# A change to a kernel

A Trainium2 kernel in raw Bass. Each change is traced through the code before it is run; then its result is given, and at the end why.

## The inputs

The reference program's inputs, by name, type and shape:

~~~text
L0_attn_x: float32 [8, 512, 128]
L0_attn_W_dq: float32 [64, 128]
L0_attn_W_uq: float32 [128, 64]
L0_attn_W_dkv: float32 [64, 128]
L0_attn_W_uk: float32 [128, 64]
L0_attn_W_uv: float32 [128, 64]
L0_attn_W_o: float32 [128, 128]
L0_ffn_wf: float32 [128, 128]
L0_ffn_uf: float32 [128, 128]
L0_ffn_bf: float32 [128]
L0_ffn_wi: float32 [128, 128]
L0_ffn_ui: float32 [128, 128]
L0_ffn_bi: float32 [128]
L0_ffn_wc: float32 [128, 128]
L0_ffn_uc: float32 [128, 128]
L0_ffn_bc: float32 [128]
L0_ffn_wo: float32 [128, 128]
L0_ffn_uo: float32 [128, 128]
L0_ffn_bo: float32 [128]
L0_ffn_in_c: float32 [128]
L0_c: float32 [8, 128]
L0_wmod: float32 [128, 768]
~~~

## The kernel

This version passes the check below. Parts that the changes do not touch are left out, as marked.

~~~python
from contextlib import ExitStack
import numpy as np
import concourse.bass as bass
from concourse import mybir
B, T, C = 8, 512, 128
NH, HS, KVL = 16, 8, 64
NT = T // 128
HG = 4
NG = NH // HG
PARTS = 3
PAIRS = ((0, 0), (0, 1), (0, 2), (1, 0), (1, 1), (2, 0))
STACK = len(PAIRS) * HS
MAX_ROW = 2 * STACK
A_ITEMS = 10
RUNS = ((0, 3, 0), (3, 2, 1), (5, 1, 2))
LOADS = 16 * 12
B_ITEMS = 5
HV = HS + 1
SET = 32 // HV
SETS = -(-NG // SET)
V_AT = HV * (SET - 1)
YT = 2
NY = NT // YT
LEAD = 2
M_AT = (2, 3, 2, 2)
SCALE = float(HS) ** -0.5
EPS = 1e-5
MASKED = -1.0e30
LOWEST = -3.0e38
# ... lines 30 to 32 left out
WIDTH = dict(W_uk=KVL, W_uv=KVL, wmod=6 * C, cT=B, bf=1, bi=1, bc=1, in_c=1)
def build(nc, x, w64, w128, bo, sel, scratch, out):
    f32, bf16 = mybir.dt.float32, mybir.dt.bfloat16
    ALU, ACT, AX = mybir.AluOpType, mybir.ActivationFunctionType, mybir.AxisListType
# ... lines 37 to 41 left out
    with ExitStack() as ctx:
        def sb(name, shape, dt=f32):
            return ctx.enter_context(nc.sbuf_tensor(name, shape, dt))
        def ps(name, shape):
            return ctx.enter_context(nc.psum_tensor(name, shape, f32))
        def sem(name):
            return ctx.enter_context(nc.semaphore(name))
        W64 = sb("W64", [KVL, 3 * C])
        W = sb("W", [128, w128_cols])
# ... lines 51 to 56 left out
        AT = sb("AT", [128, C])
        VE = sb("VE", [KVL, C])
        KE = sb("KE", [KVL, C])
        WQ = sb("WQ", [128, C])
        WK = sb("WK", [128, C])
        WV = sb("WV", [128, C])
# ... lines 63 to 71 left out
        X = sb("X", [128, B, NT, C])
        ZX = sb("ZX", [128, B, NT, C])
        stat = sb("stat", [128, 2, NT, 6])
        mv = sb("mv", [128, 2, NT, 2])
        varp = sb("varp", [128, 2, NT])
        rstd = sb("rstd", [128, 2, NT])
        xn = sb("xn", [128, 2, NT, C])
        hT = sb("hT", [128, T])
        h2T = sb("h2T", [128, T])
        parts = sb("parts", [128, 2, PARTS, T], bf16)
        rest = sb("rest", [128, 2, T])
        Qs = [sb(f"Qs{i}", [128, NH // 2, T], bf16) for i in range(2)]
        Ks = [sb(f"Ks{i}", [128, NH, T], bf16) for i in range(2)]
# ... lines 85 to 89 left out
        P = [sb(f"P{i}", [128, 10, T]) for i in range(2)]
        zt = [P[0][:, i, :].rearrange("p (t c) -> p t c", t=NT) for i in range(B)]
        Y = [sb(f"Y{i}", [128, SETS, T]) for i in range(2)]
        rden = sb("rden", [128, NT, HG, NG])
        y = sb("y", [128, NT, C])
        gf = sb("gf", [128, T])
        gi = sb("gi", [128, T])
        gg = sb("gg", [128, T])
        sT = sb("sT", [128, T])
        psA = ps("psA", [128, 2, 512])
        psB = ps("psB", [128, 4, 512])
        psY = ps("psY", [128, 512])
        psM = ps("psM", [128, 512])
        names = """gate_made centred w64_in w128_in bo_in consts setup_mm setup_v th_done silu_done mod_made state_set mod_done gate_done
            stat_done rstd_done xn_done var_done h_turned h_copied q_made q_hi q_rest q_mid q_lo k_made k_hi k_rest
            k_mid k_lo v_made v_copied stacks_in a_ready a_reduced nm_done n_part nr_done n_ready
            m_turned m_copied q_zero ks0_zero ks1_zero va_zero gcol_done sel_in w_a w_mod w_rest b_ready exp_done  pv_done y_copied y_turned r_done y_scaled
            ga_done x1_done h2_turned h2_copied f_made i_made g_made f_act i_act g_act u_done v_done s_done
            z_made z_copied cu_made cu_done zsum_done tanh_done zgate_pool zgate_done odd_ready even_ready out_done""".split()
        S = {k: sem(k) for k in names}
        x_in = [sem(f"x_in{b}") for b in range(B)]
        part_out = [[sem(f"{name}{p}_out") for p in range(PARTS)] for name in "qk"]
        S["stat2_done"], S["rstd2_done"], S["xn2_done"], S["var2_done"] = (
            sem("stat2_done"), sem("rstd2_done"), sem("xn2_done"), sem("var2_done"))
        block = ctx.enter_context(nc.Block())
        def wait(e, name, value):
            if isinstance(value, int) and value <= 0:
                return
            e.wait_ge(S[name], value)
        def key_at(h):
            return (h % 2) * (NH // 2) + h // 2
        def w(name):
            return W[:, at[name][0]:at[name][1]]
        W_dq, W_uqT, W_dkv = (W64[:, i * C:(i + 1) * C] for i in range(3))
        def on_of(s):
            return dict(pre=0 <= s + 2 < B, v=0 <= s + 1 < B, b=0 <= s < B, post=0 <= s - 1 < B,
                        post2=0 <= s - 2 < B,
                        a=[0 <= NG * s + k + LEAD < NG * B for k in range(NG)],
                        m=[0 <= NG * s + k + 1 < NG * B for k in range(NG)])
        def slots(e, job):
            for s in range(-1, B + 2):
                job(s, s % 2, on_of(s))
        def misc_users(s, on):
            order = []
            if isinstance(s, int) and s == -2:
                return [(("h", 0), "h_copied", 1)]
            def use(stage, kind, i, copied, count):
                if stage:
                    order.append(((kind, i), copied, count))
            use(on["m"][0], "m", 0, "m_copied", 4 * s + 2)
            use(on["post2"], "z", 0, "z_copied", s - 1)
            use(on["v"], "v", 0, "v_copied", s + 2)
            use(on["post"], "y", 0, "y_scaled", NY * (s - 1) + 1)
            use(on["post"], "y", 1, "y_scaled", NY * (s - 1) + 2)
            use(on["m"][1], "m", 1, "m_copied", 4 * s + 3)
            use(on["pre"], "h", 0, "h_copied", s + 3)
            use(on["pre"], "q", 0, "q_rest", s + 3)
            use(on["m"][2], "m", 2, "m_copied", 4 * s + 4)
            use(on["pre"], "k", 0, "k_rest", s + 3)
            use(on["post"], "h2", 0, "h2_copied", s)
            use(on["post"], "f", 0, "f_act", s)
            use(on["m"][3], "m", 3, "m_copied", 4 * s + 5)
            use(on["post"], "i", 0, "i_act", s)
            use(on["post"], "g", 0, "g_act", s)
            return order
        LAST_BANKS = {
            B: {("y", t): (psB[:, t, :], ("exp_done", B_ITEMS * NG * B)) for t in range(NY)},
            B + 1: {("z", 0): (psB[:, 0, :], ("y_scaled", NY * B))},
        }
        LAST_BANKS[B][("f", 0)] = (psA[:, 0, :], ("a_reduced", A_ITEMS * NG * B))
        LAST_BANKS[B][("i", 0)] = (psA[:, 1, :], ("a_reduced", A_ITEMS * NG * B))
        LAST_BANKS[B][("g", 0)] = (psY[:, :], ("y_copied", SETS * B))
        LAST_BANKS[B][("h2", 0)] = (psM[:, :], ("z_copied", B - 1))
        def bank_of(s, kind, i=0):
            if isinstance(s, int) and (kind, i) in LAST_BANKS.get(s, {}):
                return LAST_BANKS[s][kind, i][0]
            return psM[:, :]
        def misc_free(e, s, on, job):
            if isinstance(s, int) and job in LAST_BANKS.get(s, {}):
# ... lines 169 to 186 left out
        def _(sp):
            def store_parts(s):
                wait(sp, "stacks_in", LOADS * (s + 2))
                for j, name in enumerate("qk"):
                    for p in range(PARTS):
                        wait(sp, name + ("_hi", "_mid", "_lo")[p], s + 3)
                        sp.dma_start(scratch[j, p].rearrange("e d g t -> g (e d) t"), parts[:, j, p])\
                          .then_inc(part_out[j][p], 16)
            def load_stacks(s):
                wait(sp, "b_ready", B_ITEMS * NG * s)
                if s < 1:
                    wait(sp, "q_zero", s + 2)
                    wait(sp, "ks0_zero" if s < 0 else "ks1_zero", 1)
                q_, k_ = Qs[(s + 1) % 2], Ks[(s + 1) % 2]
                for e in range(2):
                    for first, n, part in RUNS:
                        if e == 0:
                            sp.wait_ge(part_out[0][part], 16 * (s + 2))
                        r = STACK * e + HS * first
                        src = scratch[0, part:part + 1, e].rearrange("p d g t -> p d (g t)")
                        sp.dma_start(q_[r:r + HS * n, :, :], src.to_broadcast([n, HS, NH // 2 * T]))\
                          .then_inc(S["stacks_in"], 16)
                for e in range(2):
                    for first, n, part in RUNS:
                        for p in range(n if e == 0 and first == 0 else 0):
                            sp.wait_ge(part_out[1][p], 16 * (s + 2))
                        r = STACK * e + HS * first
                        sp.dma_start(k_[r:r + HS * n, e * NH // 2:(e + 1) * NH // 2, :],
                                     scratch[1, 0:n, e].rearrange("p d g t -> p d (g t)"))\
                          .then_inc(S["stacks_in"], 16)
            sp.dma_start(X[:, 0], x[0].rearrange("(t p) c -> p t c", p=128)).then_inc(x_in[0], 16)
            sp.dma_start(W64[:, :], w64).then_inc(S["w64_in"], 16)
            for b in range(1, 2):
                sp.dma_start(X[:, b], x[b].rearrange("(t p) c -> p t c", p=128)).then_inc(x_in[b], 16)
            sp.dma_start(boR[:, :], bo).then_inc(S["bo_in"], 16)
            store_parts(-2)
            load_stacks(-1)
            for b in range(2, B):
                sp.dma_start(X[:, b], x[b].rearrange("(t p) c -> p t c", p=128)).then_inc(x_in[b], 16)
            def job(s, par, on):
                for k in range(NG):
                    if k == 0 and on["v"] and s >= 0:
                        load_stacks(s)
                    if k == 3 and on["pre"]:
                        store_parts(s)
            slots(sp, job)
            for b in range(B):
                sp.wait_ge(S["odd_ready" if b % 2 else "even_ready"], b // 2 + 1)
                sp.dma_start(out[b].rearrange("(t p) c -> p t c", p=128), X[:, b]).then_inc(S["out_done"], 16)
            sp.wait_ge(S["out_done"], 16 * B)
        @block.gpsimd
        def _(pool):
            def low_part(j, name, s):
                wait(pool, name + "_mid", s + 3)
                pool.tensor_tensor(parts[:, j, 2], rest[:, j], parts[:, j, 1], ALU.subtract)\
                    .then_inc(S[name + "_lo"], 1)
            c = S["consts"]
            pool.memset(ident[:, :], 0.0).then_inc(c, 1)
            pool.memset(identb[:, :], 0.0).then_inc(c, 1)
            pool.memset(causal[:, :], 0.0).then_inc(c, 1)
            pool.memset(causalT[:, :], 0.0).then_inc(c, 1)
            pool.memset(expo[:, :], -0.5).then_inc(c, 1)
            pool.memset(onesR[:, :], 1.0).then_inc(c, 1)
            pool.wait_ge(c, 6)
            for m in (ident, identb):
# ... lines 252 to 257 left out
            pool.memset(Qs[0][:, :, :].bitcast(f32), 0.0).then_inc(S["q_zero"], 1)
            wait(pool, "var_done", 1)
            pool.tensor_tensor(rstd[:, 0], varp[:, 0], expo[:, :], ALU.pow).then_inc(S["rstd_done"], 1)
            pool.memset(Ks[1][:, :, :].bitcast(f32), 0.0).then_inc(S["ks1_zero"], 1)
            low_part(0, "q", -2)
            low_part(1, "k", -2)
            pool.memset(Qs[1][:, :, :].bitcast(f32), 0.0).then_inc(S["q_zero"], 1)
            for i in range(2):
                pool.memset(Va[i][:, :, :, :], 0.0).then_inc(S["va_zero"], 1)
            pool.wait_ge(S["va_zero"], 2)
            for i in range(2):
                pool.memset(Va[i][:, :, 0:NH, V_AT + HS:V_AT + HV], 1.0).then_inc(S["va_zero"], 1)
            def power(j, var, done):
                pool.tensor_tensor(rstd[:, j], varp[:, j], expo[:, :], ALU.pow).then_inc(S[done], 1)
            def centre(b):
                wait(pool, "h_turned", b)
                pool.tensor_tensor(xn[:, 0], X[:, b], mv[:, 0, :, 0:1].to_broadcast([128, NT, C]), ALU.subtract)\
                    .then_inc(S["centred"], 1)
                wait(pool, "rstd_done", b + 1)
                wait(pool, "centred", b)
                pool.tensor_tensor(xn[:, 0], xn[:, 0], rstd[:, 0].unsqueeze(2).to_broadcast([128, NT, C]), ALU.mult)\
                    .then_inc(S["xn_done"], 1)
            def job(s, par, on):
                b = s - 1
                def gated():
                    wait(pool, "gate_done", 4)
                    for t in range(NT):
                        wait(pool, "y_scaled", NY * b + t // YT + 1)
                        pool.tensor_tensor(y[:, t], y[:, t], gate[:, b, 0, :], ALU.mult).then_inc(S["ga_done"], 1)
                        if t:
                            add(t - 1)
                    add(NT - 1)
                def add(t):
                    wait(pool, "ga_done", NT * b + t + 1)
                    pool.tensor_tensor(X[:, b, t], X[:, b, t], y[:, t], ALU.add).then_inc(S["x1_done"], 1)
                for k in range(NG):
                    if k == 0 and on["pre"]:
                        wait(pool, "var_done", s + 3)
                        power(0, None, "rstd_done")
                        centre(s + 2)
                    if k == 1 and on["post"]:
                        gated()
                    if k == 2 and on["post"]:
                        wait(pool, "var2_done", s)
                        power(1, None, "rstd2_done")
                    if k == 2 and on["pre"]:
                        low_part(0, "q", s)
                        low_part(1, "k", s)
            slots(pool, job)
            for b in range(1, B, 2):
                pool.wait_ge(S["tanh_done"], b + 1)
                gb = gate[:, b, 1, :].unsqueeze(1).to_broadcast([128, NT, C])
                pool.tensor_tensor(zt[b], zt[b], gb, ALU.mult).then_inc(S["zgate_pool"], 1)
                pool.wait_ge(S["zgate_pool"], b // 2 + 1)
                pool.tensor_tensor(X[:, b], X[:, b], zt[b], ALU.add).then_inc(S["odd_ready"], 1)
        @block.scalar
        def _(act):
            act.dma_start(W[:, 0:at["wfT"][0]], w128[:, 0:at["wfT"][0]]).then_inc(S["w_a"], 16)
            act.dma_start(W[:, at["wmod"][0]:], w128[:, at["wmod"][0]:]).then_inc(S["w_mod"], 16)
            act.dma_start(W[:, at["wfT"][0]:at["wmod"][0]], w128[:, at["wfT"][0]:at["wmod"][0]])\
               .then_inc(S["w_rest"], 16)
            act.wait_ge(S["w_mod"], 16)
            act.activation(silu_t[:, :], w("cT"), ACT.Tanh, scale=0.5).then_inc(S["th_done"], 1)
            def turned(dst, made, copied, scale, shift, b, count, bank):
                wait(act, made, count)
                wait(act, "mod_done", 4)
                act.activation(dst[:, :], bank, ACT.Identity, bias=modc[:, shift, bass.ds(b, 1)],
                               scale=modc[:, scale, bass.ds(b, 1)]).then_inc(S[copied], 1)
            def high_part(j, name, s, bank=psM[:, :]):
                wait(act, name + "_made", s + 3)
                if s >= -1:
                    for p in range(PARTS):
                        act.wait_ge(part_out[j][p], 16 * (s + 2))
                act.activation(parts[:, j, 0], bank, ACT.Copy).then_inc(S[name + "_hi"], 1)
            def mid_part(j, name, s):
                wait(act, name + "_rest", s + 3)
                act.activation(parts[:, j, 1], rest[:, j], ACT.Copy).then_inc(S[name + "_mid"], 1)
            def gate_act(dst, name, s, bias, scale):
                wait(act, name + "_made", s)
                wait(act, "s_done", s - 1)
                act.activation(dst[:, :], bank_of(s, name), ACT.Tanh, bias=bias, scale=scale)\
                   .then_inc(S[name + "_act"], 1)
            def y_copy(ypar, n, b):
                wait(act, "pv_done", NG * b + min(SET * (n + 1), NG))
                wait(act, "y_turned", NY * (b - 1))
                act.activation(Y[ypar][:, n, :], psY[:, :], ACT.Copy).then_inc(S["y_copied"], 1)
            def job(s, par, on):
                for k in range(NG):
                    for i in range(B_ITEMS):
                        if on["b"]:
                            G = 4 * s + k
                            slot = (k + i) % 2
                            wait(act, "b_ready", B_ITEMS * G + i + 1)
                            if i == 0:
                                wait(act, "pv_done", G - 1)
                            act.activation(P[k % 2][:, 2 * i:2 * i + 2, :], psB[:, 2 * slot:2 * slot + 2, :],
                                           ACT.Exp, scale=SCALE).then_inc(S["exp_done"], 1)
                        if (k, i) == (3, 4) and on["b"]:
                            y_copy(par, 0, s)
                        if (k, i) == (0, 4) and on["post"]:
                            y_copy(1 - par, 1, s - 1)
                        if i == M_AT[k] and on["m"][k]:
                            G, gk = NG * s + k + 1, (k + 1) % NG
                            rows = psM[MAX_ROW:MAX_ROW + PARTS * HG, 0:T // 2].bitcast(bf16)
                            wait(act, "m_turned", G + 1)
                            act.activation(Qs[par if k < NG - 1 else 1 - par]
                                           [MAX_ROW:MAX_ROW + PARTS * HG, 2 * gk:2 * gk + 2, :],
                                           rows.unsqueeze(1).to_broadcast([PARTS * HG, 2, T]), ACT.Copy)\
                               .then_inc(S["m_copied"], 1)
                        if (k, i) == (0, 3) and on["post2"]:
                            wait(act, "z_made", s - 1)
                            act.activation(ZX[:, s - 2], bank_of(s, "z").rearrange("p (t c) -> p t c", t=NT), ACT.Copy)\
                               .then_inc(S["z_copied"], 1)
                        if (k, i) == (0, 4) and on["v"]:
                            wait(act, "v_made", s + 2)
                            wait(act, "pv_done", 4 * s)
                            if s < 1:
                                act.wait_ge(S["va_zero"], 4)
                            act.activation(Va[1 - par][:, :, 0:NH, V_AT:V_AT + HS],
                                           psM[:, :].rearrange("p (t h d) -> p t h d", t=NT, d=HS), ACT.Copy)\
                               .then_inc(S["v_copied"], 1)
                        if (k, i) == (1, 4) and on["pre"]:
                            turned(hT, "h_turned", "h_copied", 1, 0, s + 2, s + 3, psM[:, :])
                        if (k, i) == (2, 0) and on["pre"]:
                            high_part(0, "q", s)
                        if (k, i) == (2, 3) and on["pre"]:
                            mid_part(0, "q", s)
                            high_part(1, "k", s)
                        if (k, i) == (2, 4) and on["pre"]:
                            mid_part(1, "k", s)
                        if (k, i) == (3, 0) and on["post"]:
                            turned(h2T, "h2_turned", "h2_copied", 3, 2, s - 1, s, bank_of(s, "h2"))
                        if (k, i) == (3, 1) and on["post"]:
                            gate_act(gf, "f", s, half_b[:, 0:1], 0.5)
                        if (k, i) == (3, 3) and on["post"]:
                            gate_act(gi, "i", s, half_b[:, 1:2], 0.5)
                        if (k, i) == (3, 4) and on["post"]:
                            gate_act(gg, "g", s, w("bc"), 1.0)
            turned(hT, "h_turned", "h_copied", 1, 0, 0, 1, psM[:, :])
            high_part(0, "q", -2, psB[:, 0, :])
            high_part(1, "k", -2, psB[:, 1, :])
            for n, bank in enumerate((2, 3, 0, 1)):
                act.wait_ge(S["gate_made"], n + 1)
                act.activation(gate[:, 2 * bank:2 * bank + 2],
                               psB[:, bank, :].rearrange("p (b j c) -> p b j c", b=2, j=2), ACT.Copy)\
                   .then_inc(S["gate_done"], 1)
            for i in range(2):
                act.wait_ge(S[f"ks{i}_zero"], 1)
# ... lines 406 to 411 left out
        def _(dve):
            sv = [0]
            def done_setup(ins):
                sv[0] += 1
                ins.then_inc(S["setup_v"], 1)
                return sv[0]
            def norm_stats(j, b, two, tiles=range(NT)):
                if not two and tiles[0] == 0:
                    dve.wait_ge(x_in[b], 16)
                for t in tiles:
                    if two:
                        wait(dve, "x1_done", NT * b + t + 1)
                    last = dve.bn_stats(stat[:, j, t, :], X[:, b, t, :])
                if tiles[-1] == NT - 1:
                    last.then_inc(S[f"stat{two}_done"], 1)
            def norm_mean(j, b, two):
                wait(dve, f"stat{two}_done", 2 * b + 1)
                for t in range(NT):
                    last = dve.bn_aggr(mv[:, j, t, :], stat[:, j, t, :])
                last.then_inc(S[f"stat{two}_done"], 1)
            def norm_var(j, two, count):
                wait(dve, f"stat{two}_done", 2 * count)
                dve.tensor_scalar(varp[:, j], mv[:, j, :, 1], EPS, None, ALU.add).then_inc(S[f"var{two}_done"], 1)
            def norm_apply(j, b, two, tiles=range(NT)):
                wait(dve, f"rstd{two}_done", b + 1)
                for t in tiles:
                    last = dve.tensor_scalar(xn[:, j, t], X[:, b, t, :], mv[:, j, t, 0:1], rstd[:, j, t:t + 1],
                                             ALU.subtract, ALU.mult)
                if tiles[-1] == NT - 1:
                    last.then_inc(S[f"xn{two}_done"], 1)
            def rest_part(j, name, s, bank=psM[:, :]):
                wait(dve, name + "_hi", s + 3)
                dve.tensor_tensor(rest[:, j], bank, parts[:, j, 0], ALU.subtract)\
                   .then_inc(S[name + "_rest"], 1)
            def reduce_item(G, kk, i):
                wait(dve, "a_ready", A_ITEMS * G + i + 1)
                bank = psA[:, i % 2, :].rearrange("p (n c) -> p n c", n=4)
                d = bm[:, kk % 2]
                def diagonal(n, o):
                    return dve.tensor_tensor_reduce(bank[:, n], bank[:, n], causal[:, :], 1.0, LOWEST,
                                                    ALU.add, ALU.max, o)
                if i < 4:
                    dve.tensor_reduce(d[:, i, 3, 0:3], bank[:, 0:3], AX.X, ALU.max)
                    last = diagonal(3, d[:, i, 3, 3:4])
                elif i < 8:
                    o = d[:, i - 4].rearrange("p a b -> p (a b)")
                    dve.tensor_reduce(o[:, 1:3], bank[:, 0:2], AX.X, ALU.max)
                    diagonal(2, o[:, 3:4])
                    last = diagonal(3, o[:, 4:5])
                else:
                    h = 2 * (i - 8)
                    dve.tensor_reduce(d[:, h:h + 2, 2, 0], bank[:, 0:4:2], AX.X, ALU.max)
                    diagonal(1, d[:, h, 2, 1:2])
                    last = diagonal(3, d[:, h + 1, 2, 1:2])
                last.then_inc(S["a_reduced"], 1)
            def finish_max(G, kk):
                wait(dve, "a_reduced", A_ITEMS * (G + 1))
                dve.tensor_reduce(nm[:, kk % 2], bm[:, kk % 2], AX.X, ALU.max, negate=True)\
                   .then_inc(S["nm_done"], 1)
            def part1(G, kk):
                wait(dve, "nm_done", G + 1)
                wait(dve, "m_turned", G - 1)
                dve.tensor_copy(nparts[:, kk % 2, :, 0, :], nm[:, kk % 2].rearrange("p h t -> p t h"))\
                   .then_inc(S["n_part"], 1)
            def part1r(G, kk):
                wait(dve, "n_part", 2 * G + 1)
                dve.tensor_tensor(nr[:, kk % 2], nm[:, kk % 2],
                                  nparts[:, kk % 2, :, 0, :].rearrange("p t h -> p h t"), ALU.subtract)\
                   .then_inc(S["nr_done"], 1)
            def part2(G, kk):
                wait(dve, "nr_done", G + 1)
                dve.tensor_copy(nparts[:, kk % 2, :, 1, :], nr[:, kk % 2].rearrange("p h t -> p t h"))\
                   .then_inc(S["n_part"], 1)
            def part3(G, kk):
                wait(dve, "n_part", 2 * G + 2)
                dve.tensor_tensor(nparts[:, kk % 2, :, 2, :], nr[:, kk % 2].rearrange("p h t -> p t h"),
                                  nparts[:, kk % 2, :, 1, :], ALU.subtract).then_inc(S["n_ready"], 1)
            small = [finish_max, part1, part1r, part2, part3]
            def turned_y(bank):
                tiles = bank.rearrange("p (t n c) -> p t n c", t=YT, n=SETS)
                for m in range(SETS):
                    g = slice(SET * m, min(SET * (m + 1), NG))
                    yield tiles[:, :, m].rearrange("p t (h r) -> p t h r", r=32)[:, :, :, 0:HV * (g.stop - g.start)]\
                        .rearrange("p t h (g d) -> p t h g d", d=HV), g
            def invert_y(n, b, bank):
                wait(dve, "y_turned", NY * b + n + 1)
                for heads, g in turned_y(bank):
                    last = dve.reciprocal(rden[:, YT * n:YT * n + YT, :, g], heads[:, :, :, :, HS])
                last.then_inc(S["r_done"], 1)
            def scale_y(n, b, bank):
                y_ = y[:, :, :].rearrange("p t (g h d) -> p t h g d", g=NG, d=HS)
                wait(dve, "r_done", NY * b + n + 1)
                if n == 0:
                    wait(dve, "x1_done", NT * b)
                for i in range(YT):
                    t = YT * n + i
                    for heads, g in turned_y(bank):
                        last = dve.tensor_tensor(y_[:, t, :, g], heads[:, i, :, :, 0:HS],
                                                 rden[:, t, :, g].unsqueeze(3)
                                                 .to_broadcast([128, HG, g.stop - g.start, HS]), ALU.mult)
                last.then_inc(S["y_scaled"], 1)
            def job(s, par, on):
                for k in range(NG):
                    for i in range(A_ITEMS):
                        def split(n):
                            if on["m"][k]:
                                small[n](4 * s + k + LEAD - 1, k + 1)
                        if i == 0:
                            split(0)
                        if on["a"][k]:
                            reduce_item(4 * s + k + LEAD, k, i)
                        if i < 4:
                            split(i + 1)
                        if (k, i) == (0, 3) and on["post2"]:
                            wait(dve, "g_act", s - 1)
                            wait(dve, "i_act", s - 1)
                            dve.scalar_tensor_tensor(out=gi[:, :], in0=gi[:, :], scalar=1.0, in1=gg[:, :],
                                                     op0=ALU.add, op1=ALU.mult).then_inc(S["v_done"], 1)
                        if (k, i) == (0, 6) and on["post2"]:
                            wait(dve, "v_done", s - 1)
                            wait(dve, "u_done", s - 1)
                            dve.scalar_tensor_tensor(out=sT[:, :], in0=gf[:, :], scalar=0.5, in1=gi[:, :],
                                                     op0=ALU.mult, op1=ALU.add).then_inc(S["s_done"], 1)
                        if on["pre"]:
                            if (k, i) == (2, 3):
                                rest_part(0, "q", s)
                            if (k, i) == (2, 7):
                                rest_part(1, "k", s)
                        if s + 3 < B:
                            if (k, i) in ((3, 5), (3, 6)):
                                norm_stats(0, s + 3, "", range(2 * (i - 5), 2 * (i - 5) + 2))
                            if (k, i) == (3, 7):
                                wait(dve, "centred", s + 2)
                                norm_mean(0, s + 3, "")
                            if (k, i) == (3, 8):
                                norm_var(0, "", s + 4)
                        if on["post"]:
                            if (k, i) in ((1, 1), (1, 5)):
                                invert_y(i // 4, s - 1, bank_of(s, "y", i // 4))
                            if (k, i) in ((1, 1), (1, 5)):
                                scale_y(i // 4, s - 1, bank_of(s, "y", i // 4))
                            if (k, i) == (1, 7):
                                norm_stats(1, s - 1, "2", range(0, 2))
                            if (k, i) == (2, 1):
                                norm_stats(1, s - 1, "2", range(2, NT))
                            if (k, i) == (2, 2):
                                norm_mean(1, s - 1, "2")
                            if (k, i) == (2, 4):
                                norm_var(1, "2", s)
                            if (k, i) in ((2, 6), (2, 8)):
                                norm_apply(1, s - 1, "2", range(i - 6, i - 4))
                        if (k, i) == (3, 5) and on["post"]:
                            wait(dve, "f_act", s)
                            dve.scalar_tensor_tensor(out=gf[:, :], in0=gf[:, :], scalar=1.0, in1=sT[:, :],
                                                     op0=ALU.add, op1=ALU.mult).then_inc(S["u_done"], 1)
            for j in range(2):
                done_setup(dve.memset(bm[:, j], LOWEST))
            zeroed = done_setup(dve.memset(sT[:, :], 0.0))
            dve.memset(Ks[0][:, :, :].bitcast(f32), 0.0).then_inc(S["ks0_zero"], 1)
            norm_stats(0, 0, "")
            norm_mean(0, 0, "")
            norm_var(0, "", 1)
            dve.wait_ge(S["th_done"], 1)
            dve.scalar_tensor_tensor(out=silu[:, :], in0=silu_t[:, :], scalar=1.0, in1=w("cT"),
                                     op0=ALU.add, op1=ALU.mult).then_inc(S["silu_done"], 1)
            dve.wait_ge(S["setup_mm"], 1)
            done_setup(dve.tensor_copy(WQ[:, :], psA[:, 0, 0:C]))
            done_setup(dve.tensor_copy(AT[:, :], psA[:, 1, 0:C]))
            assert done_setup(dve.tensor_copy(VE[:, :], psY[0:KVL, 0:C])) == 6
            norm_apply(0, 0, "")
            dve.wait_ge(S["mod_made"], 1)
            mod = psM[:, 0:6 * B].rearrange("p (j b) -> p j b", j=6)
            for half in range(2):
                dve.tensor_scalar(modc[:, 2 * half], mod[:, 3 * half], 0.5, None, ALU.mult)\
                   .then_inc(S["mod_done"], 1)
                dve.tensor_scalar(modc[:, 2 * half + 1], mod[:, 3 * half + 1], 0.5, 1.0, ALU.mult, ALU.add)\
                   .then_inc(S["mod_done"], 1)
            raw = done_setup(dve.tensor_scalar(gcol[:, :, :], mod[:, 2:6:3], 0.5, None, ALU.mult))
            assert raw == 7
            dve.wait_ge(S["setup_mm"], 2)
            done_setup(dve.tensor_copy(KE[:, :], psB[0:KVL, 2, 0:C]))
            assert done_setup(dve.tensor_copy(WV[:, :], psB[:, 3, 0:C])) == 9
            dve.wait_ge(S["setup_v"], raw)
            done_setup(dve.tensor_scalar(gsign[:, :, :], gcol[:, :, :], 0.0, 2.0, ALU.is_ge, ALU.mult))
            n = done_setup(dve.scalar_tensor_tensor(out=gabs[:, :, :], in0=gcol[:, :, :], scalar=-1.0,
                                                    in1=gcol[:, :, :], op0=ALU.mult, op1=ALU.max))
            dve.wait_ge(S["setup_v"], n)
            n = done_setup(dve.tensor_scalar(gabs[:, :, :], gabs[:, :, :], 0.25, None, ALU.max))
            dve.wait_ge(S["setup_mm"], 3)
            done_setup(dve.tensor_copy(WK[:, :], psB[:, 1, 0:C]))
            dve.wait_ge(S["setup_v"], n)
            dve.scalar_tensor_tensor(out=gcol[:, :, :], in0=gsign[:, :, :], scalar=-1.0, in1=gabs[:, :, :],
                                     op0=ALU.add, op1=ALU.mult).then_inc(S["gcol_done"], 1)
            for j, name in enumerate("qk"):
                rest_part(j, name, -2, psB[:, j, :])
                wait(dve, name + "_rest", 1)
                dve.tensor_copy(parts[:, j, 1], rest[:, j]).then_inc(S[name + "_mid"], 1)
            norm_stats(0, 1, "")
            norm_mean(0, 1, "")
            norm_var(0, "", 2)
            dve.wait_ge(S["w_rest"], 16)
            dve.wait_ge(S["setup_v"], zeroed)
            dve.tensor_scalar(sT[:, :], sT[:, :], w("in_c"), 2.0, ALU.add, ALU.mult).then_inc(S["state_set"], 1)
            dve.tensor_scalar(half_b[:, :], W[:, at["bf"][0]:at["bi"][1]], 0.5, None, ALU.mult)\
               .then_inc(S["state_set"], 1)
            u4 = W[:, at["ufT"][0]:at["uoT"][1]]
            dve.tensor_scalar(u4, u4, 0.5, None, ALU.mult).then_inc(S["state_set"], 1)
            slots(dve, job)
            dve.wait_ge(S["z_copied"], B)
            dve.wait_ge(S["cu_made"], 1)
            cu = psB[:, 1, :].rearrange("p (t c) -> p t c", t=NT)
            def finish_even(b):
                dve.wait_ge(S["tanh_done"], b + 1)
                gb = gate[:, b, 1, :].unsqueeze(1).to_broadcast([128, NT, C])
                dve.tensor_tensor(zt[b], zt[b], gb, ALU.mult).then_inc(S["zgate_done"], 1)
                dve.wait_ge(S["zgate_done"], b // 2 + 1)
                dve.tensor_tensor(X[:, b], X[:, b], zt[b], ALU.add).then_inc(S["even_ready"], 1)
# ... lines 629 to 634 left out
        def _(pe):
            def mm(o, l, r, start=True, stop=True):
                return pe.matmul(o, l, r, start=start, stop=stop)
            pe.wait_ge(S["w64_in"], 16)
            pe.wait_ge(S["w_a"], 16)
            mm(psA[:, 0, 0:C], W_dq, W_uqT)
            mm(psA[:, 1, 0:C], W_uqT, W_dq)
            mm(psY[0:KVL, 0:C], w("W_uv"), w("W_oT")).then_inc(S["setup_mm"], 1)
            pe.wait_ge(S["silu_done"], 1)
            wm = w("wmod").rearrange("p (j c) -> p j c", j=6)
            for j in range(6):
                last = mm(psM[:, j * B:(j + 1) * B], wm[:, j], silu[:, :])
            last.then_inc(S["mod_made"], 1)
            pe.wait_ge(S["setup_v"], 6)
            mm(psB[0:KVL, 2, 0:C], w("W_uk"), AT[:, :])
            mm(psB[:, 3, 0:C], W_dkv, VE[:, :]).then_inc(S["setup_mm"], 1)
            pe.wait_ge(S["consts"], 10)
            pe.wait_ge(S["mod_done"], 4)
            pe.wait_ge(S["setup_v"], 7)
            pe.wait_ge(S["xn_done"], 1)
            for t in range(NT):
                last = pe.transpose(psM[:, t * 128:(t + 1) * 128], xn[:, 0, t], ident[:, :])
            last.then_inc(S["h_turned"], 1)
            pe.wait_ge(S["setup_v"], 9)
            mm(psB[:, 1, 0:C], W_dkv, KE[:, :]).then_inc(S["setup_mm"], 1)
            pe.wait_ge(S["h_copied"], 1)
            mm(psB[:, 0, :], WQ[:, :], hT[:, :]).then_inc(S["q_made"], 1)
            pe.wait_ge(S["setup_v"], 13)
            mm(psB[:, 1, :], WK[:, :], hT[:, :]).then_inc(S["k_made"], 1)
            pe.wait_ge(S["gcol_done"], 1)
            for bank in (2, 3, 0, 1):
                if bank == 0:
                    pe.wait_ge(S["k_rest"], 1)
                for n in range(4):
                    b, j = 2 * bank + n // 2, n % 2
                    last = mm(psB[:, bank, n * 128:(n + 1) * 128],
                              gcol[:, j, b:b + 1].to_broadcast([128, 128]), ident[:, :])
                last.then_inc(S["gate_made"], 1)
            pe.wait_ge(S["gate_done"], 4)
            def scores_max(G, gk, bpar, i):
                wait(pe, "a_reduced", A_ITEMS * G + i - 1)
                q_, k_ = Qs[bpar], Ks[bpar]
                bank = psA[:, i % 2, :]
                def tile(h, t, c0):
                    n_ = (t + 1) * 128
                    hh = gk * HG + h
                    return mm(bank[:, c0:c0 + n_], q_[0:MAX_ROW, hh // 2, t * 128:(t + 1) * 128],
                              k_[0:MAX_ROW, key_at(hh), 0:n_])
# ... lines 683 to 695 left out
                def tile(h, kb, bank, c0):
                    hh = k * HG + h
                    mm(psB[:, 2 * slot + bank, c0:c0 + T - kb * 128],
                       k_[:, key_at(hh), kb * 128:(kb + 1) * 128], q_[:, hh // 2, kb * 128:T], c0 == 0, False)
                def mask(bank, step, n):
                    o = psB[:, 2 * slot + bank, :].rearrange("p (n c) -> p n c", n=4)[:, 0:step * (n - 1) + 1:step]
                    return mm(o, identb[:, :], causalT[:, :].unsqueeze(1).to_broadcast([128, n, 128]), False, True)
# ... lines 703 to 716 left out
            def p_view(p_, h, kb):
                if kb == 0:
                    return p_[:, h, 0:512]
                if kb == 1:
                    return p_[:, 4 + h, 0:384]
                if kb == 3:
                    return p_[:, 4 + h, 384:512]
                return p_[:, 8 + h // 2, (h % 2) * 256:(h % 2) * 256 + 256]
# ... lines 725 to 738 left out
            def job(s, par, on):
                def max_rows(k):
                    G = 4 * s + k + 1
                    misc_free(pe, s, on, ("m", k))
                    wait(pe, "n_ready", G + 1)
                    for seg, t in enumerate((2, 0, 1, 3)):
                        o = psM[MAX_ROW:MAX_ROW + PARTS * HG, t * 64:(t + 1) * 64].bitcast(bf16)
                        last = pe.transpose(o, nparts[:, (k + 1) % 2, seg].rearrange("p a h -> p (a h)"),
                                            identb[:, :])
                    last.then_inc(S["m_turned"], 1)
                def turn(dst_j, name, ready, count, jb):
                    bank = bank_of(s, *jb)
                    misc_free(pe, s, on, jb)
                    wait(pe, ready, count)
                    for t in range(NT):
                        last = pe.transpose(bank[:, t * 128:(t + 1) * 128], xn[:, dst_j, t], ident[:, :])
                    last.then_inc(S[name], 1)
                def project(weight, name, jb, count):
                    misc_free(pe, s, on, jb)
                    wait(pe, "h_copied", count)
                    mm(psM[:, :], weight, hT[:, :]).then_inc(S[name], 1)
                def turn_y(n):
                    misc_free(pe, s, on, ("y", n))
                    wait(pe, "y_copied", SETS * s)
                    for t in range(YT):
                        for m in range(SETS):
                            c0 = (t * SETS + m) * 128
                            t0 = (n * YT + t) * 128
                            last = pe.transpose(bank_of(s, "y", n)[:, c0:c0 + 128], Y[1 - par][:, m, t0:t0 + 128],
                                                ident[:, :])
                    last.then_inc(S["y_turned"], 1)
                def gate_state(name, bank, first):
                    wait(pe, "state_set", 3)
                    wait(pe, "s_done", s - 1)
                    return mm(bank, w("u" + name), sT[:, :], first, not first)
                def gate_input(name, bank, first):
                    wait(pe, "h2_copied", s)
                    return mm(bank, w("w" + name), h2T[:, :], first, not first)
                def gate_mm(weights, name):
                    misc_free(pe, s, on, (name, 0))
                    bank = bank_of(s, name)
                    gate_input(weights, bank, True)
                    gate_state(weights, bank, False).then_inc(S[name + "_made"], 1)
                for k in range(NG):
                    for i in range(B_ITEMS):
# ... lines 784 to 789 left out
                        if on["a"][k]:
                            G = 4 * s + k + LEAD
# ... lines 792 to 807 left out
                        if (k, i) == (0, 4) and on["v"]:
                            misc_free(pe, s, on, ("v", 0))
                            wait(pe, "h_copied", s + 2)
                            for t in range(NT):
                                last = mm(psM[:, t * 128:(t + 1) * 128], hT[:, t * 128:(t + 1) * 128], WV[:, :])
# ... lines 813 to 832 left out
            pe.wait_ge(S["s_done"], B)
            pe.wait_ge(S["bo_in"], 16)
            pe.wait_ge(S["y_scaled"], NY * B)
            for t in range(NT):
# ... lines 837 to 840 left out
def kernel(**inputs):
# ... lines 842 to 860 left out
    aps = [nc.dram_tensor(k, v.shape, mybir.dt.from_np(v.dtype), kind="ExternalInput").ap()
           for k, v in arrays.items()]
    scratch = nc.dram_tensor("scratch", [2, PARTS, 2, HS, NH // 2, T], mybir.dt.bfloat16, kind="Internal").ap()
    out = nc.dram_tensor("out", [B, T, C], f32, kind="ExternalOutput").ap()
# ... lines 865 to 868 left out
~~~

## The check

Each version is built for the chip and then run in the instruction-level simulator with its race detector on. The run must end, and the outputs must be finite and agree with the reference within bounds. A version can fail by a data race, a semaphore race, a deadlock, NaN or inf, wrong values, a read of memory that it has not written, or a refusal by the build. The simulator fills memory that was never written with NaN and refuses most reads of bytes that still belong to an earlier tile. The race detector takes semaphore waits and drains, with what follows from them, as order. Queue order serves between TensorE's matmuls and transposes, except in the row-tile case below; on another engine it does not order a compute instruction's write after an earlier compute instruction's read, whatever the distance. It also counts as data races, when nothing orders them, two engines on one PSUM bank and 32-partition quadrant, reads included; two matmuls from different row tiles of one tiling mode into one bank and quadrant; and two Pool instructions in which different Q7 cores both read or both write the same 16 partitions, the cores being counted from each operand's start partition. A wait on an engine's compute instruction covers its earlier compute instructions. Most reads of SBUF or PSUM bytes last written under another tensor's name are refused, padding included.

## Change 1, to the kernel above

~~~diff
--- before.py
+++ after.py
@@ -100,8 +100,8 @@
         psB = ps("psB", [128, 4, 512])
         psY = ps("psY", [128, 512])
         psM = ps("psM", [128, 512])
-        names = """gate_made centred w64_in w128_in bo_in consts setup_mm setup_v th_done silu_done mod_made state_set mod_done gate_done
-            stat_done rstd_done xn_done var_done h_turned h_copied q_made q_hi q_rest q_mid q_lo k_made k_hi k_rest
+        names = """gate_made centred centred2 w64_in w128_in bo_in consts setup_mm setup_v th_done silu_done mod_made state_set mod_done gate_done
+            stat_done rstd_done xn_done var_done h_turned h_copied q_made q_hi q_copied k_copied q_rest q_mid q_lo k_made k_hi k_rest
             k_mid k_lo v_made v_copied stacks_in a_ready a_reduced nm_done n_part nr_done n_ready
             m_turned m_copied q_zero ks0_zero ks1_zero va_zero gcol_done sel_in w_a w_mod w_rest b_ready exp_done  pv_done y_copied y_turned r_done y_scaled
             ga_done x1_done h2_turned h2_copied f_made i_made g_made f_act i_act g_act u_done v_done s_done
@@ -143,9 +143,9 @@
             use(on["post"], "y", 1, "y_scaled", NY * (s - 1) + 2)
             use(on["m"][1], "m", 1, "m_copied", 4 * s + 3)
             use(on["pre"], "h", 0, "h_copied", s + 3)
-            use(on["pre"], "q", 0, "q_rest", s + 3)
+            use(on["pre"], "q", 0, "q_copied", s + 2)
             use(on["m"][2], "m", 2, "m_copied", 4 * s + 4)
-            use(on["pre"], "k", 0, "k_rest", s + 3)
+            use(on["pre"], "k", 0, "k_copied", s + 2)
             use(on["post"], "h2", 0, "h2_copied", s)
             use(on["post"], "f", 0, "f_act", s)
             use(on["m"][3], "m", 3, "m_copied", 4 * s + 5)
@@ -236,6 +236,11 @@
             sp.wait_ge(S["out_done"], 16 * B)
         @block.gpsimd
         def _(pool):
+            def rest_part(j, name, s):
+                wait(pool, name + "_copied", s + 2)
+                wait(pool, name + "_hi", s + 3)
+                pool.tensor_tensor(rest[:, j], rest[:, j], parts[:, j, 0], ALU.subtract)\
+                    .then_inc(S[name + "_rest"], 1)
             def low_part(j, name, s):
                 wait(pool, name + "_mid", s + 3)
                 pool.tensor_tensor(parts[:, j, 2], rest[:, j], parts[:, j, 1], ALU.subtract)\
@@ -267,16 +272,16 @@
             pool.wait_ge(S["va_zero"], 2)
             for i in range(2):
                 pool.memset(Va[i][:, :, 0:NH, V_AT + HS:V_AT + HV], 1.0).then_inc(S["va_zero"], 1)
-            def power(j, var, done):
+            def power(j, done):
                 pool.tensor_tensor(rstd[:, j], varp[:, j], expo[:, :], ALU.pow).then_inc(S[done], 1)
-            def centre(b):
-                wait(pool, "h_turned", b)
-                pool.tensor_tensor(xn[:, 0], X[:, b], mv[:, 0, :, 0:1].to_broadcast([128, NT, C]), ALU.subtract)\
-                    .then_inc(S["centred"], 1)
-                wait(pool, "rstd_done", b + 1)
-                wait(pool, "centred", b)
-                pool.tensor_tensor(xn[:, 0], xn[:, 0], rstd[:, 0].unsqueeze(2).to_broadcast([128, NT, C]), ALU.mult)\
-                    .then_inc(S["xn_done"], 1)
+            def centre(j, b, two):
+                wait(pool, "h2_turned" if two else "h_turned", b)
+                pool.tensor_tensor(xn[:, j], X[:, b], mv[:, j, :, 0:1].to_broadcast([128, NT, C]), ALU.subtract)\
+                    .then_inc(S[f"centred{two}"], 1)
+                wait(pool, f"rstd{two}_done", b + 1)
+                wait(pool, f"centred{two}", b + 1 if two else b)
+                pool.tensor_tensor(xn[:, j], xn[:, j], rstd[:, j].unsqueeze(2).to_broadcast([128, NT, C]), ALU.mult)\
+                    .then_inc(S[f"xn{two}_done"], 1)
             def job(s, par, on):
                 b = s - 1
                 def gated():
@@ -293,14 +298,18 @@
                 for k in range(NG):
                     if k == 0 and on["pre"]:
                         wait(pool, "var_done", s + 3)
-                        power(0, None, "rstd_done")
-                        centre(s + 2)
+                        power(0, "rstd_done")
+                        centre(0, s + 2, "")
                     if k == 1 and on["post"]:
                         gated()
                     if k == 2 and on["post"]:
                         wait(pool, "var2_done", s)
-                        power(1, None, "rstd2_done")
+                        power(1, "rstd2_done")
+                        if s < B:
+                            centre(1, s - 1, "2")
                     if k == 2 and on["pre"]:
+                        rest_part(0, "q", s)
+                        rest_part(1, "k", s)
                         low_part(0, "q", s)
                         low_part(1, "k", s)
             slots(pool, job)
@@ -329,6 +338,9 @@
                     for p in range(PARTS):
                         act.wait_ge(part_out[j][p], 16 * (s + 2))
                 act.activation(parts[:, j, 0], bank, ACT.Copy).then_inc(S[name + "_hi"], 1)
+                if s >= -1:
+                    wait(act, name + "_lo", s + 2)
+                    act.activation(rest[:, j], bank, ACT.Copy).then_inc(S[name + "_copied"], 1)
             def mid_part(j, name, s):
                 wait(act, name + "_rest", s + 3)
                 act.activation(parts[:, j, 1], rest[:, j], ACT.Copy).then_inc(S[name + "_mid"], 1)
@@ -381,9 +393,10 @@
                         if (k, i) == (2, 0) and on["pre"]:
                             high_part(0, "q", s)
                         if (k, i) == (2, 3) and on["pre"]:
+                            high_part(1, "k", s)
+                        if (k, i) == (3, 0) and on["pre"]:
                             mid_part(0, "q", s)
-                            high_part(1, "k", s)
-                        if (k, i) == (2, 4) and on["pre"]:
+                        if (k, i) == (3, 2) and on["pre"]:
                             mid_part(1, "k", s)
                         if (k, i) == (3, 0) and on["post"]:
                             turned(h2T, "h2_turned", "h2_copied", 3, 2, s - 1, s, bank_of(s, "h2"))
@@ -439,10 +452,6 @@
                                              ALU.subtract, ALU.mult)
                 if tiles[-1] == NT - 1:
                     last.then_inc(S[f"xn{two}_done"], 1)
-            def rest_part(j, name, s, bank=psM[:, :]):
-                wait(dve, name + "_hi", s + 3)
-                dve.tensor_tensor(rest[:, j], bank, parts[:, j, 0], ALU.subtract)\
-                   .then_inc(S[name + "_rest"], 1)
             def reduce_item(G, kk, i):
                 wait(dve, "a_ready", A_ITEMS * G + i + 1)
                 bank = psA[:, i % 2, :].rearrange("p (n c) -> p n c", n=4)
@@ -532,11 +541,6 @@
                             wait(dve, "u_done", s - 1)
                             dve.scalar_tensor_tensor(out=sT[:, :], in0=gf[:, :], scalar=0.5, in1=gi[:, :],
                                                      op0=ALU.mult, op1=ALU.add).then_inc(S["s_done"], 1)
-                        if on["pre"]:
-                            if (k, i) == (2, 3):
-                                rest_part(0, "q", s)
-                            if (k, i) == (2, 7):
-                                rest_part(1, "k", s)
                         if s + 3 < B:
                             if (k, i) in ((3, 5), (3, 6)):
                                 norm_stats(0, s + 3, "", range(2 * (i - 5), 2 * (i - 5) + 2))
@@ -558,7 +562,7 @@
                                 norm_mean(1, s - 1, "2")
                             if (k, i) == (2, 4):
                                 norm_var(1, "2", s)
-                            if (k, i) in ((2, 6), (2, 8)):
+                            if s == B and (k, i) in ((2, 6), (2, 8)):
                                 norm_apply(1, s - 1, "2", range(i - 6, i - 4))
                         if (k, i) == (3, 5) and on["post"]:
                             wait(dve, "f_act", s)
@@ -603,7 +607,9 @@
             dve.scalar_tensor_tensor(out=gcol[:, :, :], in0=gsign[:, :, :], scalar=-1.0, in1=gabs[:, :, :],
                                      op0=ALU.add, op1=ALU.mult).then_inc(S["gcol_done"], 1)
             for j, name in enumerate("qk"):
-                rest_part(j, name, -2, psB[:, j, :])
+                wait(dve, name + "_hi", 1)
+                dve.tensor_tensor(rest[:, j], psB[:, j, :], parts[:, j, 0], ALU.subtract)\
+                   .then_inc(S[name + "_rest"], 1)
                 wait(dve, name + "_rest", 1)
                 dve.tensor_copy(parts[:, j, 1], rest[:, j]).then_inc(S[name + "_mid"], 1)
             norm_stats(0, 1, "")
~~~

### Trace

1. The hunks in order.
 - Names: adds `centred2`, `q_copied`, `k_copied`.
 - `misc_users`: psM is released after q and k by `q_copied`/`k_copied` at s+2, no longer by `q_rest`/`k_rest` at s+3.
 - Pool gains `rest_part`, in place on `rest[:, j]`.
 - `power` loses an unused argument; `centre` takes `j, b, two`.
 - Pool `job`: `centre(1, s - 1, "2")` if s < B, then two `rest_part` calls before the `low_part` calls.
 - ACT `high_part`: for s >= -1, waits `_lo` and copies the bank to `rest`.
 - ACT `job`: `mid_part` moves to (3,0) and (3,2).
 - DVE: loses `rest_part` and its calls at (2,3) and (2,7); `norm_apply(1, ...)` runs only at s == B; the setup rest is inlined.

2. Names. `S = {k: sem(k) for k in names}` creates the three new ones. `f"centred{two}"` gives `centred` or `centred2`; `rstd2_done` and `xn2_done` are made separately. `rest_part` on Pool is defined before use, and the setup code on DVE no longer calls the deleted one. All names resolve.

3. Counts of `q_copied`. The copy runs under `if s >= -1`, so s=-1 gives 1, s=0 gives 2, s=5 gives 7. Both `misc_users` and Pool ask for s+2: 1, 2, 7. The setup pass (-2) uses psB and increments nothing. The last pre slot is s=5. `q_rest`: DVE gives 1 in setup, Pool at s=-1 gives 2, and `mid_part` waits s+3=2. The counts match.

4. Is psM released too early? ACT reads the bank twice: for `parts[:, j, 0]`, then for `rest`. The later one increments `q_copied`, and a wait on an engine's compute instruction covers its earlier compute instructions. DVE no longer reads psM for q and k, so ACT is the only reader. The body of `misc_free` is partly left out; the printed entries carry the right semaphore and count. No bank conflict is visible.

5. Does ACT overwrite `rest[:, j]` while older readers run? Readers at s-1 are Pool's `rest_part`, ACT's `mid_part` and Pool's `low_part`. ACT waits `wait(act, name + "_lo", s + 2)`. Lows count 1 at -2 and 2 at -1, so s+2 is the low of s-1. That low waited for `_mid`, and the mid waited for `_rest`. All three are behind the wait, ACT's own earlier read included. At s=-1 the readers are DVE's setup copy (which incremented `_mid`) and Pool's low of -2; both are covered by `q_lo` >= 1.

6. Pool's in-place subtract. It waits `_copied` s+2 (the f32 data) and `_hi` s+3 (the bf16 part). Operands are SBUF, f32 and bf16, partitions 0 to 127, the mix `low_part` already gives Pool; PSUM is not touched, which matters since the Trainium skill says GpSimd cannot access PSUM. The result is bank minus high part in f32, the former value. `low_part` reads `rest` after `_mid`, which follows ACT's wait on `_rest`, so the Pool-to-Pool read is ordered by semaphores. The skill's warning that consecutive Pool instructions are no barrier between cores is met by that, and the core split is the same anyway.

7. `parts`. `parts[:, j, 0]` and `[:, j, 1]` are rewritten only after `high_part` waits on all three `part_out[j][p]` at 16*(s+2), the stores of s-1. For `parts[:, j, 2]`, Pool's low at s waits `_mid` s+3, behind that same ACT wait. The delay of `mid_part` changes nothing here. Pool's read of `parts[:, j, 0]` at s-1 precedes the low, hence the store.

8. `centre(1, b, "2")` at b=0: `wait(pool, "h2_turned", 0)` returns; subtract gives `centred2`=1; then waits `rstd2_done` 1 and `centred2` b+1=1. At b=3: `h2_turned` 3 means the turns of 0..2 have finished reading `xn[:, 1]`; `centred2` 4 is the fourth. At b=6 (s=7): 6 and 7. For j=0, the first call has b=1 and gives `centred`=1, so waiting b stays right.
 Inputs: `var2_done` s covers DVE's `bn_aggr` into `mv[:, 1]`. `X[:, b]` was written by Pool's adds; DVE's stats waited `x1_done`, so `var2_done` brings that order back to Pool.

9. The waits that left DVE with `norm_apply` (`rstd2_done`). Could DVE overwrite `mv[:, 1]` or `varp[:, 1]` at s+1 while Pool still reads them? DVE at (3,5) of s waits `f_act` s. That follows `f_made`, `h2_copied`, `h2_turned`, hence PE's wait on `xn2_done` in `turn` and Pool's multiply with everything before it. The exact argument line of that `turn` call is left out, but the count of turns and `xn2_done` is one per batch. DVE is therefore behind Pool's reads. `rstd[:, 1]` rewritten by `power` at s+1 is behind `var2_done` s+1, so behind the same chain.

10. Handover at s=8. Pool has made seven `xn2_done`; DVE makes the eighth, for b=7. DVE waited `f_act` 7 in slot 7, so PE's reads of `xn[:, 1]` and Pool's writes are finished; `rstd2_done` 8 is Pool's power, still issued at s=8. The increments come in a fixed order from two engines.

11. The waits that left DVE with `rest_part` (`q_hi`, `k_hi`). They ordered DVE, and thereby Pool through `var_done`, after `xn_done`. Is `power(0, ...)` at s+1, which rewrites `rstd[:, 0]`, still after the multiply of s? Pool itself waits `q_hi` s+3 in `rest_part`; that follows `q_made`, `h_copied`, `h_turned` and the wait for `xn_done`. Yes. For DVE's `mv[:, 0]` and `varp[:, 0]`, `wait(dve, "centred", s + 2)` at (3,7) remains and covers Pool's power and its subtract.

12. Two increment sources for `q_rest`/`k_rest`: DVE's setup, then Pool. Pool's increment at s=-1 needs `q_hi` 2, which needs `q_lo` 1, which needs DVE's mid and its rest. The first increment is always DVE's, so a wait for 1 cannot be met by Pool's alone.

13. Deadlock. ACT at (3,0) waits Pool's `q_rest`. Pool first needs `var2_done` (DVE at (2,4)), `h2_turned` of the previous batch, `rstd2_done`, then `q_copied` from ACT (2,0). DVE at (2,4) needs score items of k=2 and `x1_done` from Pool's k=1; none needs ACT beyond k=2. Pool's second `rest_part` needs `k_copied` from ACT (2,3), before (3,0). Pool's `low_part` of q needs ACT (3,0), and k needs (3,2); ACT's `mid_part` of k needs only `k_rest`, issued before both lows.
 ACT's `_lo` wait in `high_part` follows `part_out[j][2]`, whose store already waited that low. The h2 transpose needs `xn2_done`, which Pool makes before any rest. SP's `store_parts(s)` finishes after (3,2) plus the lows; `load_stacks(s + 1)` waits for that, and its scores come at k=2 of slot s+1. Nothing in slot s needs that load. No cycle.

14. Final writes of `X[:, b]` by DVE or Pool wait on `tanh_done`. DVE's order through `f_act` and Pool's through `h2_turned` put Pool's new read of `X[:, b]` earlier.

15. Weighing. No fault was found. The riskiest new access is ACT's write of `rest[:, j]` shared by three engines; `wait(act, name + "_lo", s + 2)` closes it, and the `f_act` chain closes the DVE wait that left with `norm_apply`. What remains is the left-out `misc_free` and the PE placement lines. The forecast is a pass.

Verdict before the run: it passes the check (chance of passing: 88 in 100).

### Result

The version passed the check.

## Why change 1 passed

A near version deadlocked:

~~~text
DeadlockException: Deadlock detected!
simulate(): machine quiescent with 20 timeline(s) still parked — deadlock:
  core 0 I-1573: parked on SemWait { wait: SyncWait { sync_type: semaphore, id: 136, ant_name: Some("a_ready"), wait_mode: sem_ge_imm, wait_value: Some(9), wait_reg: None }, receive_overhead_ns: 7 }
  core 0 I-3560: parked on SemWait { wait: SyncWait { sync_type: semaphore, id: 123, ant_name: Some("q_copied"), wait_mode: sem_ge_imm, wait_value: Some(2), wait_reg: None }, receive_overhead_ns: 12 }
[cut]
~~~

From that version to this one:

~~~diff
--- before.py
+++ after.py
@@ -144,7 +144,7 @@
             use(on["m"][1], "m", 1, "m_copied", 4 * s + 3)
             use(on["pre"], "h", 0, "h_copied", s + 3)
-            use(on["pre"], "q", 0, "q_copied", s + 3)
+            use(on["pre"], "q", 0, "q_copied", s + 2)
             use(on["m"][2], "m", 2, "m_copied", 4 * s + 4)
-            use(on["pre"], "k", 0, "k_copied", s + 3)
+            use(on["pre"], "k", 0, "k_copied", s + 2)
             use(on["post"], "h2", 0, "h2_copied", s)
             use(on["post"], "f", 0, "f_act", s)
@@ -238,5 +238,5 @@
         def _(pool):
             def rest_part(j, name, s):
-                wait(pool, name + "_copied", s + 3)
+                wait(pool, name + "_copied", s + 2)
                 wait(pool, name + "_hi", s + 3)
                 pool.tensor_tensor(rest[:, j], rest[:, j], parts[:, j, 0], ALU.subtract)\
@@ -393,9 +393,10 @@
                         if (k, i) == (2, 0) and on["pre"]:
                             high_part(0, "q", s)
+                        if (k, i) == (2, 3) and on["pre"]:
+                            high_part(1, "k", s)
                         if (k, i) == (3, 0) and on["pre"]:
                             mid_part(0, "q", s)
                         if (k, i) == (3, 2) and on["pre"]:
                             mid_part(1, "k", s)
-                            high_part(1, "k", s)
                         if (k, i) == (3, 0) and on["post"]:
                             turned(h2T, "h2_turned", "h2_copied", 3, 2, s - 1, s, bank_of(s, "h2"))
~~~

Slot -1 is where it could most easily have broken. The new copy runs only under `if s >= -1`, so `q_copied` stands at 1 after slot -1. The setup pass counts in `q_hi` and `q_rest` but not here. `wait(pool, name + "_copied", s + 2)` and `use(on["pre"], "q", 0, "q_copied", s + 2)` ask for 1, which that slot gives.

The near version asked for s + 3 = 2. The message shows I-3560 parked on `q_copied` 2, likely Pool's `rest_part` or the TensorE wait before the k projection; no engine is named. The second copy is ACT's in slot 0, behind `mid_part(0, "q", s)`, which needs `q_rest` 2 from Pool. I-1573, on `a_ready` 9, fits G=0, i=8 (`A_ITEMS * G + i + 1`), in slot -1 at k=2, so TensorE stopped there too.

Its ACT order held a second cycle: `mid_part(1, "k", s)` waits `k_rest` 2, Pool needs `k_hi` 2 first, and `high_part(1, "k", s)` stood behind that wait. Now it runs at (2,3). That cycle alone: not run.

The deciding rule comes from the code: a wait may ask only for increments that do not lie behind it.

On a chip. No chip run of this version is shown, and a pass in the simulator leaves that open.

The trace in hindsight. The forecast was right. Step 3 decided it: copies 1, 2 and 7 at s=-1, 0 and 5 against waits of s+2. Step 13 closed the ACT order, with `k_copied` at (2,3) before `mid_part`. Step 12 reaches `q_lo` 1 through `part_out[j][2]`, whose store waits that low, so its claim holds. Steps 4, 9 and 13 rested partly on left-out lines: the body of `misc_free`, the arguments of the h2 `turn` call, and the placement in TensorE's `job`. The result settles these doubts for the check. Step 15 named ACT's write of `rest[:, j]` as the riskiest access; the near run broke at the count of step 3 instead.

To carry over. When a new semaphore replaces one that a setup pass also incremented, recount its waits from the first slot. Where one in-order engine both feeds and consumes another engine's step, check that the feeding instruction comes before the wait.
